# Transformer block: causal attention, two layer norms, gated feed-forward with integer weights

A Trainium2 kernel in raw Bass for eight cores, and a series of changes to it. Each change is traced through the code, then its result is given.

Each of eight cores takes one of two sets of query rows of a sequence, and a `role` register selects the instruction streams that `programs(r)` builds for it. `Plan` fixes the order on three engines: `plan.pe` lists projections, scores, products, transposes and network matmuls, `plan.act` the Exp, Silu and norm functions, and `plan.dve` the evictions, masks and norms. Scores go to three PSUM pairs `ps_s[m % 3]`, Exp fills eleven `PT` slots, and the products accumulate in `ps_o`. SBUF regions are reused by hand-placed addresses, so `y1`, `hT` and `wd_sb` lie over bytes whose last readers are done. Counting semaphores such as `sem_ev`, `sem_exp`, `sem_mask` and `sem_o` order the engines, and each DMA adds 16 to its semaphore.

## The inputs

The reference program's inputs, by name, type and shape, before any split over the cores:

~~~text
L0_attn_x: float32 [4, 4096, 1024]
L0_attn_Wq: float32 [16, 1024, 64]
L0_attn_bq: float32 [16, 64]
L0_attn_Wk: float32 [16, 1024, 64]
L0_attn_bk: float32 [16, 64]
L0_attn_Wv: float32 [16, 1024, 64]
L0_attn_bv: float32 [16, 64]
L0_attn_Wo: float32 [1024, 1024]
L0_attn_bo: float32 [1024]
L0_ffn_w_gate: int32 [3072, 1024]
L0_ffn_w_up: int32 [3072, 1024]
L0_ffn_w_down: int32 [1024, 3072]
~~~

## The kernel

This version passes the check below.

~~~python
import itertools
import numpy as np
import ml_dtypes
from contextlib import ExitStack
import concourse.bass as bass
import concourse.mybir as mybir
from concourse.bass_utils import run_bass_kernel_spmd
F32 = mybir.dt.float32
BF16 = mybir.dt.bfloat16
I32 = mybir.dt.int32
AF = mybir.ActivationFunctionType
ALU = mybir.AluOpType
SEQ, EMB, NHEAD, DHEAD, HID = 4096, 1024, 16, 64, 3072
NPAIR, NEC, NHC = 8, 8, 24
NTC = SEQ // 128
NQ = 2176
SCALE = 0.125
FS2 = 1.0 / (127.0 * 127.0)
EPS = 1e-5
NSLOT = 11
STEP = 2
LAG = 16
PROJECTED = 7
NROWS = 7
SBUF0 = 16512
KB = 1024
class Role:
    def __init__(self, rows, sets, parts, ny2):
        self.rows = rows
        self.n = sum(b - a for a, b in rows)
        self.keys = max(b for _, b in rows)
        self.chunks = self.keys // 128
        self.xblocks = [(k, min(512, self.keys - k)) for k in range(0, self.keys, 512)]
        self.blocks = []
        self.spans = []
        q0 = 0
        for a, b in rows:
            self.blocks += [(q0 + r - a, min(256, b - r), r // 128) for r in range(a, b, 256)]
            self.spans += [(q0 + r - a, min(512, b - r)) for r in range(a, b, 512)]
            q0 += b - a
        self.sets = sets
        self.nset = sum(sets)
        self.parts = parts
        self.ny2 = ny2
    def key(self, q):
        for a, b in self.rows:
            if q < b - a:
                return a + q
            q -= b - a
ROLES = (Role(((768, 2944),), (9, 8), (384, 512), 3),
         Role(((0, 768), (2944, 4096)), (8, 7), (512, 448), 4))
class Plan:
    SCORES, PRODUCTS, CHANGE, EXP, MASK, EVICT, DIVIDE = 1, 0.28, 0.5, 4.7, 1.5, 5, 6
    def __init__(self, role):
        self.role = role
        self.quarters = []
        self.block_end = []
        for p in range(NPAIR):
            for b, (_, n, k0) in enumerate(role.blocks):
                for kc in range(k0 + n // 128):
                    for qt in range(max(kc - k0, 0), n // 128):
                        self.quarters.append((p, b, kc, qt))
                self.block_end.append(len(self.quarters) - 1)
        n = len(self.quarters)
        self.tiles = [range(h, min(h + 4, n)) for h in range(0, n, 4)]
        self.steps = -(-len(self.tiles) // STEP)
        self.masked = {}
        self.for_scores = {}
        self.for_products = {}
        self.need = {}
        for h, (p, b, kc, qt) in enumerate(self.quarters):
            if self.diagonal(h):
                self.masked.setdefault(h // 4, len(self.masked))
            span = b if p == 0 else max(j for j, (q0, _) in enumerate(role.spans) if q0 <= role.blocks[b][0])
            for u in (('K', p, kc // 4), ('Q', p, span)):
                if u not in self.need:
                    self.for_scores.setdefault(h, []).append(u)
                    self.need[u] = h // (4 * STEP)
            u = ('V', p // 2, kc // 2)
            if u not in self.need:
                self.for_products.setdefault(h, []).append(u)
                self.need[u] = h // (4 * STEP) + 1
        self.units = []
        self.unit_no = {}
        self.bank = []
        self.before = []
        self.last_in = [None] * 3
        self.pe = []
        self.act = []
        self.dve = []
        self.waves = []
        self.pass_end = []
        q0 = 0
        for half, part in enumerate(role.parts):
            q1 = q0 + 128 * role.sets[half]
            parts = range(q0, q1, part)
            early = range(4) if half == 0 else range(0)
            for q in parts:
                self.waves += [(half * NHC + i, q, part) for i in early]
            for i in range(len(early), NHC):
                self.waves += [(half * NHC + i, q, part) for q in parts]
            self.pass_end.append(len(self.waves) - 1)
            q0 = q1
        first = self._first_units()
        for i, u in enumerate(first):
            self._unit(*u, bank=i % 3)
        self.nfirst = len(first)
        self._attention()
        self._network()
    def size(self, u):
        if u[0] == 'K':
            return self.role.xblocks[u[2]][1] // 64
        if u[0] == 'Q':
            return self.q_rows(u)[1] // 64
        if u[0] == 'V':
            return 4 * len(self.v_chunks(u))
        return dict(W=8, Y=24, T=2)[u[0]]
    def q_rows(self, u):
        return self.role.blocks[u[2]][:2] if u[1] == 0 else self.role.spans[u[2]]
    def v_chunks(self, u):
        return range(2 * u[2], min(2 * u[2] + 2, self.role.chunks))
    def diagonal(self, h):
        _, b, kc, qt = self.quarters[h]
        return kc == self.role.blocks[b][2] + qt
    def _first_units(self):
        if self.role is ROLES[0]:
            return [('K', 0, 0), ('V', 0, 0), ('V', 0, 1), ('K', 0, 1), ('Q', 0, 0), ('V', 0, 2), ('V', 0, 3)]
        out = []
        for i in range(7):
            out += [('K', 0, i), ('V', 0, 2 * i), ('V', 0, 2 * i + 1)]
            if i == 1:
                out += [('Q', 0, 0), ('Q', 0, 1)]
            if i == 2:
                out += [('Q', 0, 2), ('K', 1, 0), ('K', 1, 1)]
            if i > 2:
                out += [('K', 1, i - 1)]
        return out + [('Q', 0, 3)]
    def _attention(self):
        n, nb = len(self.tiles), len(self.role.blocks)
        shares = self._shares()
        norms = {}
        todo = []
        clock = act = 0
        exp_end = {}
        exp_ready = {}
        bank_free = o_free = 0
        ready = []
        for g in range(self.steps):
            here = range(STEP * g, min(STEP * g + STEP, n))
            begin = max(clock, exp_end.get(STEP * g - 3, 0))
            for m in here:
                clock = max(clock, exp_end.get(m - 3, 0)) + self.SCORES
                act = exp_end[m] = max(act, clock) + self.EXP
                self.pe.append(('S', m))
                self.act.append(('X', m))
                exp_ready[m] = act + 1
                if m in self.masked:
                    todo.append((act, ('M', m)))
                    exp_ready[m] += self.MASK * sum(self.diagonal(h) for h in self.tiles[m])
            for qt in norms.get(g - 1, ()):
                self.act.append(('R', qt))
                todo.append((act + 3, ('N', qt)))
            clock += self.CHANGE
            for m in range(max(STEP * g - STEP, 0), STEP * g):
                ready += self.tiles[m]
            queue = list(shares.get(g, ()))
            while queue or ready and (clock < begin + STEP * self.EXP or len(ready) > LAG):
                may_u = queue and (queue[0][1] > 0 or clock >= bank_free)
                p_time = 0
                if ready:
                    p_time = exp_ready[ready[0] // 4]
                    if self._first(ready[0]):
                        p_time = max(p_time, o_free)
                may_p = ready and clock >= p_time
                border = any(self._first(h) for h in ready[1:])
                if not may_u and not may_p:
                    if not queue and self._first(ready[0]) and g < self.steps - 1:
                        break
                    clock = min(([bank_free] if queue else []) + ([p_time] if ready else []))
                elif may_u and not (may_p and border):
                    u, first, last = queue.pop(0)
                    if first == 0:
                        self._new(*u)
                        done = self.quarters[ready[0]] if ready else self.quarters[4 * STEP * g]
                        assert u[0] != 'V' or done[0] >= 2 * u[1] - 2, u
                        assert u[0] != 'W' or ('O', nb * 7 + u[1] // 2) in self.pe, u
                    no = self.unit_no[u]
                    self.pe.append(('U', (no, first, last)))
                    clock += last - first
                    if last == self.size(u):
                        todo.append((clock, ('E', no)))
                        bank_free = clock + self.EVICT
                        if u[0] == 'W' and u[2] == 1:
                            norms.setdefault(g, []).append(u[1])
                else:
                    h = ready.pop(0)
                    block = self._products(h)
                    clock += self.PRODUCTS
                    if block is not None:
                        todo.append((clock, ('D', block)))
                        o_free = clock + self.DIVIDE
            clock += self.CHANGE
        self.late_p = ready + [h for m in here for h in self.tiles[m]]
        self.dve += [what for _, what in sorted(todo, key=lambda x: x[0])]
        done = {what for what in self.dve if what[0] == 'N'}
        self.late = [qt for g in sorted(norms) for qt in norms[g] if ('N', qt) not in done]
    def _first(self, h):
        return self.quarters[h][2:] == (0, 0)
    def _products(self, h):
        self.pe.append(('P', h))
        if h not in self.block_end:
            return None
        block = self.block_end.index(h)
        if block:
            self.pe.append(('O', block - 1))
        return block
    def _shares(self):
        out = {}
        nb = len(self.role.blocks)
        def last_step(p):
            return self.block_end[nb * p + nb - 1] // (4 * STEP)
        units = []
        for u, need in self.need.items():
            if u in self.unit_no:
                continue
            kind, a, i = u
            first = 0
            if kind in 'KQ' and a >= 2:
                first = last_step(a - 2)
            elif kind == 'V' and a >= 2:
                first = last_step(2 * a - 3) + 5
            units.append((first, need, u))
        begin = last_step(NPAIR - 2) + PROJECTED
        units = [(first, min(need, begin), u) for first, need, u in units]
        self._spread(out, sorted(units, key=lambda x: x[1]), range(begin))
        rows = []
        for qt in range(NROWS):
            first = self.block_end[nb * (NPAIR - 1) + qt // 2 + 1] // (4 * STEP) + 5
            rows += [(first, self.steps, ('W', qt, 0)), (first, self.steps, ('W', qt, 1))]
            if qt:
                rows.append((first, self.steps, ('T', qt - 1)))
        self._spread(out, rows, range(begin, self.steps))
        return out
    def _spread(self, out, units, steps):
        units = list(units)
        flow = [self.size(u) for _, _, u in units]
        left = 0
        needs = [need for _, need, _ in units]
        now, done = None, 0
        for g in steps:
            here = out[g] = []
            total, rate = 0, 0.0
            for need, size in zip(needs, flow):
                total += size
                rate = max(rate, total / max(need - g, 1))
            left += rate
            for k, size in enumerate(flow):
                part = min(size, rate)
                flow[k] -= part
                rate -= part
            while now or units:
                must = (now or units[0])[1] <= g + 1
                if not now:
                    may = [x for x in units if x[0] <= g]
                    if not may or left < 2 and not must:
                        break
                    now = may[0]
                    units.remove(now)
                size = self.size(now[2])
                share = size - done if must or left >= size - done - 2.5 or size < 8 else 4
                here.append((now[2], done, done + share))
                done += share
                left -= share
                if done < size:
                    break
                assert g < now[1], (g, now)
                now, done = None, 0
                if left < 8 and not (units and units[0][1] <= g + 1):
                    break
        assert not units and not now
    def _waves(self, *ws):
        for w in ws:
            self.pe.append(('G', w))
            self.act.append(('G', w))
            self.dve.append(('H', w))
    def _network(self):
        role, nb = self.role, len(self.block_end)
        ring = itertools.cycle((0, 2, 1))
        def unit(*u):
            self._unit(*u, bank=next(ring))
        unit('W', NROWS, 0)
        for h in self.late_p:
            block = self._products(h)
            if block is not None:
                self.dve.append(('D', block))
        for qt in self.late:
            if ('R', qt) not in self.act:
                self.act.append(('R', qt))
            self.dve.append(('N', qt))
        w = 0
        for qt in range(NROWS, role.nset):
            if qt > NROWS:
                unit('T', qt - 2)
                unit('W', qt, 0)
                self.dve.append(('N', qt - 1))
            unit('W', qt, 1)
            if qt == NROWS + 1:
                self.pe.append(('O', nb - 1))
                self.dve.append(('B', nb - 1))
            self._waves(w)
            self.act.append(('R', qt))
            w += 1
        unit('T', role.nset - 2)
        self.dve.append(('N', role.nset - 1))
        self._waves(w)
        unit('T', role.nset - 1)
        w += 1
        q0 = 0
        for half in range(2):
            self._waves(*range(w, self.pass_end[half] + 1))
            w = self.pass_end[half] + 1
            for qt in range(q0, q0 + role.sets[half]):
                unit('Y', qt, 0)
                if qt > q0:
                    self.dve.append(('N', role.nset + qt - 1))
                unit('Y', qt, 1)
                self.act.append(('R', role.nset + qt))
            self.dve.append(('N', role.nset + qt))
            q0 += role.sets[half]
    def _new(self, *unit, bank=0):
        no = self.unit_no[unit] = len(self.units)
        self.units.append(unit)
        self.bank.append(bank)
        self.before.append(self.last_in[bank])
        self.last_in[bank] = no
        return no
    def _unit(self, *unit, bank=0):
        u = self._new(*unit, bank=bank)
        self.pe.append(('U', (u, 0, self.size(unit))))
        self.dve.append(('E', u))
    def done(self, *unit):
        return self.unit_no[unit] + 1
    def all_done(self, kind, a):
        return max(no for no, u in enumerate(self.units) if u[:2] == (kind, a)) + 1
def build():
    nc = bass.Bass("TRN2", target_bir_lowering=False)
    es = ExitStack()
    d = {}
    for name, shape, dt in [
        ('x', (8, 128, NEC, 512), F32), ('xq', (NQ, EMB), F32),
        ('wq', (NPAIR, 128, NEC, 128), F32), ('wk', (NPAIR, 128, NEC, 128), F32),
        ('wv', (4, 128, NEC, 256), F32), ('wo', (128, NPAIR, EMB), F32),
        ('bq', (128, NPAIR), F32), ('bk', (128, NPAIR), F32),
        ('bo', (128, EMB), F32), ('bv', (128, NPAIR), F32),
        ('wg', (NHC, 128, NEC, 128), I32), ('wu', (NHC, 128, NEC, 128), I32),
        ('wd', (128, NHC, EMB), I32),
        ('mk', (128, 128), BF16), ('ident', (128, 128), BF16), ('role', (1, 1), I32),
    ]:
        d[name] = nc.dram_tensor(name, list(shape), dt, kind="ExternalInput").ap()
    y = nc.dram_tensor('y', [NQ, EMB], F32, kind="ExternalOutput").ap()
    es.enter_context(nc.sbuf_tensor('arena', [128, 207 * KB], mybir.dt.uint8))
    ps_s = [es.enter_context(nc.psum_tensor(f'ps_s{i}', [128, 2, 512], F32)) for i in range(3)]
    ps_u = es.enter_context(nc.psum_tensor('ps_u', [128, 512], F32))
    bank_o = es.enter_context(nc.psum_tensor('bank_o', [128, 512], F32))
    ps_o = bank_o[:, 0:260].rearrange("p (q h f) -> p q h f", q=2, h=2)
    ps_t = bank_o[:, 260:388].bitcast(BF16)
    unit_banks = [ps_u[:], ps_s[2][:, 0, :], ps_s[2][:, 1, :]]
    def sem(name):
        return es.enter_context(nc.semaphore(name))
    sem_const = sem('sem_const')
    sem_preset = sem('sem_preset')
    sem_x0 = [sem(f'sem_x0{i}') for i in range(4)]
    sem_xin = [None] + [sem(f'sem_xin{i}') for i in range(1, 8)]
    sem_wk = [sem(f'sem_wk{i}') for i in range(2)]
    sem_wq = [sem(f'sem_wq{i}') for i in range(2)]
    sem_wv = [sem(f'sem_wv{i}') for i in range(2)]
    sem_wo = sem('sem_wo')
    sem_wgu = [sem(f'sem_wgu{i}') for i in range(4)]
    sem_wd = sem('sem_wd')
    sem_bo = [sem(f'sem_bo{i}') for i in range(12)]
    sem_xq = [sem(f'sem_xq{i}') for i in range(12)]
    sem_unit = sem('sem_unit')
    sem_ev = sem('sem_ev')
    sem_s = sem('sem_s')
    sem_exp = sem('sem_exp')
    sem_mask = sem('sem_mask')
    sem_pv = sem('sem_pv')
    sem_block = sem('sem_block')
    sem_rec = sem('sem_rec')
    sem_o = sem('sem_o')
    sem_tr = sem('sem_tr')
    sem_ot = sem('sem_ot')
    sem_bn = sem('sem_bn')
    sem_mv = sem('sem_mv')
    sem_ln = sem('sem_ln')
    sem_rs = sem('sem_rs')
    sem_n = sem('sem_n')
    sem_g = sem('sem_g')
    sem_u = sem('sem_u')
    sem_silu = sem('sem_silu')
    sem_h = sem('sem_h')
    sem_y = [sem(f'sem_y{i}') for i in range(4)]
    def place(name, kb, shape, dt):
        return nc.alloc_sbuf_tensor_at(name, list(shape), dt, offset=SBUF0 + int(kb * KB))
    wgb = place('wgb', 80, [128, 4, NEC, 128], BF16)
    wub = place('wub', 88, [128, 4, NEC, 128], BF16)
    V2 = place('V2', 96, [128, 2, NTC, 4, 65], BF16)
    wo_sb = place('wo_sb', 96, [128, NPAIR, EMB], BF16)
    wq_sb = place('wq_sb', 152.5, [128, 2, NEC, 128], BF16)
    wk_sb = place('wk_sb', 156.5, [128, 2, NEC, 128], BF16)
    wv_sb = place('wv_sb', 160.5, [128, 2, NEC, 256], BF16)
    xq_sb = [place(f'xq_sb{i}', kb, [128, EMB], F32)
             for i, kb in enumerate((160.5, 164.5, 191.5, 195.5, 199.5, 64, 68, 72, 76, 52, 56, 60))]
    PT = place('PT', 168.5, [128, NSLOT, 2, 512], BF16)
    o_nat = place('o_nat', 190.5, [128, 2, 2, 128], BF16)
    gs = place('gs', 203.5, [128, 2, 512], BF16)
    ident = place('ident_sb', 206, [128, 128], BF16)
    mask_sb = place('mask_sb', 206.25, [128, 128], BF16)
    rec = place('rec', 206.5, [128, 2, 2, 2], F32)
    bv_sb = place('bv_sb', 206.65625, [128, NPAIR], F32)
    bq_sb = place('bq_sb', 206.6875, [128, NPAIR], F32)
    bk_sb = place('bk_sb', 206.71875, [128, NPAIR], F32)
    eps_sb = place('eps_sb', 206.75, [128, 1], F32)
    st = place('st', 206.78125, [128, 2, 2, 6], F32)
    mv = place('mv', 206.875, [128, 2, 2], F32)
    ln_sb = place('ln_sb', 206.90625, [128, 2, 1], F32)
    rs = place('rs', 206.9375, [128, 2, 1], F32)
    consts = [('bq', bq_sb), ('bk', bk_sb), ('bv', bv_sb), ('mk', mask_sb), ('ident', ident)]
    def programs(r):
        role = ROLES[r]
        plan = Plan(role)
        nq, ny2, nblock = role.n, role.ny2, len(role.blocks)
        ntile = len(plan.tiles)
        rows_pass = 128 * max(role.sets)
        def place(name, kb, shape, dt):
            return nc.alloc_sbuf_tensor_at(f'{name}_{r}', list(shape), dt, offset=SBUF0 + int(kb * KB))
        o_allT = place('o_allT', 0, [128, NPAIR, nq], BF16)
        x1T = place('x1T', 0, [128, NEC, nq], BF16)
        xT = place('xT', (34, 32)[r], [128, NEC, role.keys], BF16)
        x1 = place('x1', (34, 32)[r], [128, role.nset, EMB], BF16)
        y2 = place('y2', (68, 64)[r], [128, ny2, EMB], F32)
        y1 = place('y1', (124, 129)[r], [128, 2, (1280, EMB)[r]], F32)[:, :, 0:EMB]
        hT = place('hT', 96, [128, NHC, rows_pass], BF16)
        K2T = place('K2T', 129, [128, 2, role.keys], BF16)
        Q2T = place('Q2T', (140.5, 145)[r], [128, 2, nq], BF16)
        wd_sb = place('wd_sb', (150, 144)[r], [128, NHC, EMB], BF16)
        def hslot(hc):
            return (hc + 8) % NHC
        def pass_row(q):
            return q if q < 128 * role.sets[0] else q - 128 * role.sets[0]
        def xq_slot(qt):
            return qt if qt < 12 else qt - 8
        def block_rows(b):
            return b // nblock, *role.blocks[b % nblock][:2]
        def sync_program(sp):
            for qt in range(role.nset):
                if qt < 2:
                    sp.wait_ge(sem_unit, plan.all_done('V', 3))
                elif qt == 5:
                    sp.wait_ge(sem_unit, plan.all_done('K', 7))
                    sp.wait_ge(sem_unit, plan.all_done('Q', 7))
                elif qt >= 12:
                    sp.wait_ge(sem_ev, plan.done('W', xq_slot(qt), 1))
                sp.dma_start(xq_sb[xq_slot(qt)][:], d['bo']).then_inc(sem_bo[xq_slot(qt)], 16)
            for j in range(role.nset):
                sp.wait_ge(sem_n, role.nset + j + 1)
                sp.dma_start(y[j * 128:(j + 1) * 128], y2[:, j % ny2]).then_inc(sem_y[j % ny2], 16)
            for i in range(ny2):
                sp.wait_ge(sem_y[i], 16 * len(range(i, role.nset, ny2)))
        def gpsimd_program(pool):
            def load_qk(p):
                if p >= 2:
                    pool.wait_ge(sem_unit, plan.all_done('K', p - 2))
                    pool.wait_ge(sem_unit, plan.all_done('Q', p - 2))
                pool.dma_start(wk_sb[:, p % 2], d['wk'][p]).then_inc(sem_wk[p % 2], 16)
                pool.dma_start(wq_sb[:, p % 2], d['wq'][p]).then_inc(sem_wq[p % 2], 16)
            def load_v(g):
                if g >= 2:
                    pool.wait_ge(sem_unit, plan.all_done('V', g - 2))
                pool.dma_start(wv_sb[:, g % 2], d['wv'][g]).then_inc(sem_wv[g % 2], 16)
            def load_x(b):
                k, n = role.xblocks[b]
                pool.dma_start(xT[:, :, k:k + n], d['x'][b][:, :, 0:n]).then_inc(sem_xin[b], 16)
            def add_rows(qt):
                slot = xq_slot(qt)
                pool.wait_ge(sem_bo[slot], 16 * (qt // 12 + 1))
                pool.dma_start(xq_sb[slot][:], d['xq'][qt * 128:(qt + 1) * 128],
                               accum_op=ALU.add).then_inc(sem_xq[slot], 16)
            def load_gu(i):
                if i >= 4:
                    pool.wait_ge(sem_u, max(w for w, x in enumerate(plan.waves) if x[0] == i - 4) + 1)
                hc = i % NHC
                pool.dma_start(wgb[:, i % 4], d['wg'][hc]).then_inc(sem_wgu[i % 4], 16)
                pool.dma_start(wub[:, i % 4], d['wu'][hc]).then_inc(sem_wgu[i % 4], 16)
            for i in range(4):
                ecs = slice(2 * i, 2 * i + 2)
                pool.dma_start(xT[:, ecs, 0:512], d['x'][0][:, ecs, :]).then_inc(sem_x0[i], 16)
            load_v(0)
            pool.dma_start(wq_sb[:, 0], d['wq'][0]).then_inc(sem_wq[0], 16)
            load_x(1)
            if r == 1:
                load_x(2)
                load_qk(1)
            else:
                load_x(2)
            for a in range(2):
                pool.memset(V2[:, a, :, :, 64:65], 1.0).then_inc(sem_preset, 1)
            for b in range(3, len(role.xblocks)):
                load_x(b)
            if r == 0:
                load_qk(1)
            load_v(1)
            load_qk(2)
            load_v(2)
            load_qk(3)
            load_v(3)
            for p in range(4, NPAIR):
                load_qk(p)
            pool.wait_ge(sem_pv, plan.block_end[nblock * 6 - 1] // 4 + 1)
            pool.dma_start(wo_sb[:], d['wo']).then_inc(sem_wo, 16)
            for qt in range(5):
                add_rows(qt)
            pool.wait_ge(sem_unit, plan.all_done('K', 7))
            pool.wait_ge(sem_unit, plan.all_done('Q', 7))
            for i in range(4):
                load_gu(i)
            for qt in range(5, role.nset):
                add_rows(qt)
            def load_wd(c):
                pool.dma_start(wd_sb[:, 4 * c:4 * c + 4], d['wd'][:, 4 * c:4 * c + 4]).then_inc(sem_wd, 16)
            pool.wait_ge(sem_pv, ntile)
            for c in range(3):
                load_wd(c)
            pool.wait_ge(sem_tr, NPAIR * nblock)
            load_gu(4)
            for c in range(3, 6):
                load_wd(c)
                load_gu(2 + c)
            for i in range(8, 2 * NHC):
                load_gu(i)
        def tensor_program(pe):
            def project(unit, ps, first, last):
                kind, a, i = unit
                size = plan.size(unit)
                if kind == 'K':
                    if first == 0:
                        pe.wait_ge(sem_wk[a % 2], 16 * (a // 2 + 1))
                        if a == 0 and i:
                            pe.wait_ge(sem_xin[i], 16)
                    k, n = role.xblocks[i]
                    for ec in range(NEC * first // size, NEC * last // size):
                        if a == 0 and i == 0 and ec % 2 == 0:
                            pe.wait_ge(sem_x0[ec // 2], 16)
                        inst = pe.matmul(ps[:, 0:n], wk_sb[:, a % 2, ec, :], xT[:, ec, k:k + n],
                                         start=(ec == 0), stop=(ec == NEC - 1))
                elif kind == 'Q':
                    q0, n = plan.q_rows(unit)
                    k = role.key(q0)
                    if first == 0:
                        pe.wait_ge(sem_wq[a % 2], 16 * (a // 2 + 1))
                        if a == 0 and k + n > 512:
                            pe.wait_ge(sem_xin[(k + n - 1) // 512], 16)
                    for ec in range(NEC * first // size, NEC * last // size):
                        inst = pe.matmul(ps[:, 0:n], wq_sb[:, a % 2, ec, :], xT[:, ec, k:k + n],
                                         start=(ec == 0), stop=(ec == NEC - 1))
                else:
                    if first == 0:
                        pe.wait_ge(sem_wv[a % 2], 16 * (a // 2 + 1))
                    for j in range(2 * first, 2 * last):
                        h, ec = j // NEC, j % NEC
                        c = 2 * i + h
                        inst = pe.matmul(ps[:, h * 256:(h + 1) * 256],
                                         xT[:, ec, c * 128:(c + 1) * 128],
                                         wv_sb[:, a % 2, ec, :],
                                         start=(ec == 0), stop=(ec == NEC - 1))
                return inst
            def rows_out(unit, ps, first, last):
                _, qt, half = unit
                if first == 0:
                    pe.wait_ge(sem_wo, 16)
                    pe.wait_ge(sem_ot, nblock * 7 + qt // 2 + 1)
                for hdc in range(first, last):
                    inst = pe.matmul(ps, o_allT[:, hdc, qt * 128:(qt + 1) * 128],
                                     wo_sb[:, hdc, half * 512:(half + 1) * 512],
                                     start=(hdc == 0), stop=(hdc == NPAIR - 1))
                return inst
            def block_out(b):
                if b == 0:
                    pe.wait_ge(sem_const, 16 * len(consts))
                pe.wait_ge(sem_o, b + 1)
                for i in range(block_rows(b)[2] // 128):
                    inst = pe.transpose(ps_t[:, i * 128:(i + 1) * 128], o_nat[:, b % 2, i, :], ident[:])
                inst.then_inc(sem_tr, 1)
            def transposed(qt, ps):
                pe.wait_ge(sem_n, qt + 1)
                out = ps.bitcast(BF16).rearrange("p (e k) -> p e k", k=128)
                for ec in range(NEC):
                    inst = pe.transpose(out[:, ec, :], x1[:, qt, ec * 128:(ec + 1) * 128], ident[:])
                return inst
            def down(unit, ps):
                _, qt, half = unit
                if qt == 0 and half == 0:
                    pe.wait_ge(sem_wd, 16 * 6)
                if half == 0:
                    last = max(w for w, (i, q, n) in enumerate(plan.waves)
                               if q <= 128 * qt + 127 < q + n and i % NHC == NHC - 1)
                    pe.wait_ge(sem_h, last + 1)
                q = pass_row(128 * qt)
                for hc in range(NHC):
                    inst = pe.matmul(ps, hT[:, hslot(hc), q:q + 128],
                                     wd_sb[:, hc, half * 512:(half + 1) * 512],
                                     start=(hc == 0), stop=(hc == NHC - 1))
                return inst
            def scores(m):
                if m >= 3:
                    pe.wait_ge(sem_exp, m - 2)
                elif m == 2:
                    pe.wait_ge(sem_ev, plan.nfirst)
                h = plan.tiles[m][0]
                while h <= plan.tiles[m][-1]:
                    p, b, kc, qt = plan.quarters[h]
                    n = 2 if h < plan.tiles[m][-1] and plan.quarters[h + 1][:3] == (p, b, kc) else 1
                    for k in range(n):
                        for u in plan.for_scores.get(h + k, ()):
                            pe.wait_ge(sem_ev, plan.done(*u))
                    c, q = 128 * (h % 4), role.blocks[b][0] + 128 * qt
                    for i in range(2):
                        rows = slice(64 * i, 64 * i + 64)
                        inst = pe.matmul(ps_s[m % 3][:, i, c:c + 128 * n],
                                         K2T[rows, p % 2, kc * 128:(kc + 1) * 128],
                                         Q2T[rows, p % 2, q:q + 128 * n],
                                         start=True, stop=True, tile_position=(64 * i, 0))
                    h += n
                inst.then_inc(sem_s, 1)
            def products(h):
                p, b, kc, qt = plan.quarters[h]
                m = h // 4
                if h == 0:
                    pe.wait_ge(sem_preset, 3)
                if h and kc == 0 and qt == 0:
                    pe.wait_ge(sem_o, nblock * p + b)
                for u in plan.for_products.get(h, ()):
                    pe.wait_ge(sem_ev, plan.done(*u))
                if plan.diagonal(h):
                    pe.wait_ge(sem_mask, plan.masked[m] + 1)
                else:
                    pe.wait_ge(sem_exp, m + 1)
                c = 128 * (h % 4)
                for k in range(2):
                    inst = pe.matmul(ps_o[:, qt, k, :], PT[:, m % NSLOT, k, c:c + 128],
                                     V2[:, (p // 2) % 2, kc, 2 * (p % 2) + k, :],
                                     start=(kc == 0 and qt == 0 and k == 0),
                                     stop=plan.diagonal(h), skip_group_check=True)
                if h == plan.block_end[0]:
                    inst.then_inc(sem_block, 1)
                if h == plan.tiles[m][-1]:
                    inst.then_inc(sem_pv, 1)
            def wave(w):
                i, q, n = plan.waves[w]
                hc = i % NHC
                if w == 0:
                    pe.wait_ge(sem_exp, ntile)
                if w == min(k for k, x in enumerate(plan.waves) if x[0] == i):
                    pe.wait_ge(sem_wgu[i % 4], 32 * (i // 4 + 1))
                if hc == 0:
                    pe.wait_ge(sem_ev, plan.done('T', (q + n - 1) // 128))
                if w >= 2:
                    pe.wait_ge(sem_silu, w - 1)
                for ec in range(NEC):
                    inst = pe.matmul(ps_s[w % 2][:, 0, 0:n], wgb[:, i % 4, ec, :], x1T[:, ec, q:q + n],
                                     start=(ec == 0), stop=(ec == NEC - 1))
                inst.then_inc(sem_g, 1)
                if w >= 2:
                    pe.wait_ge(sem_h, w - 1)
                for ec in range(NEC):
                    inst = pe.matmul(ps_s[w % 2][:, 1, 0:n], wub[:, i % 4, ec, :], x1T[:, ec, q:q + n],
                                     start=(ec == 0), stop=(ec == NEC - 1))
                inst.then_inc(sem_u, 1)
            for what, no in plan.pe:
                if what == 'U':
                    no, first, last = no
                    unit, ps = plan.units[no], unit_banks[plan.bank[no]]
                    if first == 0 and plan.before[no] is not None:
                        pe.wait_ge(sem_ev, plan.before[no] + 1)
                    if first == 0 and plan.bank[no] and no >= plan.nfirst:
                        pe.wait_ge(sem_exp, ntile)
                    if unit[0] == 'W':
                        inst = rows_out(unit, ps, first, last)
                    elif unit[0] == 'T':
                        inst = transposed(unit[1], ps)
                    elif unit[0] == 'Y':
                        inst = down(unit, ps)
                    else:
                        inst = project(unit, ps, first, last)
                    if last == plan.size(unit):
                        inst.then_inc(sem_unit, 1)
                elif what == 'S':
                    scores(no)
                elif what == 'P':
                    products(no)
                elif what == 'O':
                    block_out(no)
                else:
                    wave(no)
        def scalar_program(act):
            act.wait_ge(sem_preset, 3)
            for what, no in plan.act:
                if what == 'X':
                    act.wait_ge(sem_s, no + 1)
                    if no >= NSLOT:
                        act.wait_ge(sem_pv, no - NSLOT + 1)
                    act.activation(PT[:, no % NSLOT], ps_s[no % 3][:], AF.Exp,
                                   scale=SCALE).then_inc(sem_exp, 1)
                elif what == 'R':
                    act.wait_ge(sem_mv, no + 1)
                    act.activation(ln_sb[:, no % 2], mv[:, no % 2, 1:2], AF.Ln,
                                   bias=eps_sb[:]).then_inc(sem_ln, 1)
                    act.wait_ge(sem_ln, no + 1)
                    act.activation(rs[:, no % 2], ln_sb[:, no % 2], AF.Exp,
                                   scale=-0.5).then_inc(sem_rs, 1)
                else:
                    act.wait_ge(sem_g, no + 1)
                    if no >= 2:
                        act.wait_ge(sem_h, no - 1)
                    n = plan.waves[no][2]
                    act.activation(gs[:, no % 2, 0:n], ps_s[no % 2][:, 0, 0:n], AF.Silu,
                                   scale=1.0 / 127.0).then_inc(sem_silu, 1)
        def vector_program(dve):
            def project(unit, ps):
                kind, a, i = unit
                if kind == 'K':
                    k, n = role.xblocks[i]
                    dve.tensor_scalar(K2T[:, a % 2, k:k + n], ps[:, 0:n],
                                      bk_sb[:, a:a + 1], None, ALU.add).then_inc(sem_ev, 1)
                elif kind == 'Q':
                    q, n = plan.q_rows(unit)
                    dve.tensor_scalar(Q2T[:, a % 2, q:q + n], ps[:, 0:n],
                                      bq_sb[:, a:a + 1], None, ALU.add).then_inc(sem_ev, 1)
                else:
                    c = plan.v_chunks(unit)
                    dve.tensor_copy(V2[:, a % 2, c[0]:c[-1] + 1, :, 0:64],
                                    ps[:, 0:256 * len(c)].rearrange("p (c h f) -> p c h f", h=4, f=64)
                                    ).then_inc(sem_ev, 1)
            def rows_in(b):
                dve.wait_ge(sem_tr, b + 1)
                p, q, n = block_rows(b)
                dve.tensor_scalar(o_allT[:, p, q:q + n], ps_t[:, 0:n], bv_sb[:, p:p + 1], None,
                                  ALU.add).then_inc(sem_ot, 1)
            def normalised(b):
                if b:
                    dve.wait_ge(sem_tr, b)
                else:
                    dve.wait_ge(sem_block, 1)
                n = block_rows(b)[2] // 128
                dve.reciprocal(rec[:, b % 2, 0:n], ps_o[:, 0:n, :, 64]).then_inc(sem_rec, 1)
                if b:
                    rows_in(b - 1)
                dve.wait_ge(sem_rec, b + 1)
                dve.tensor_mul(o_nat[:, b % 2, 0:n].rearrange("p q (h f) -> p q h f", f=64),
                               ps_o[:, 0:n, :, 0:64],
                               rec[:, b % 2, 0:n].unsqueeze(3).broadcast_to([128, n, 2, 64])).then_inc(sem_o, 1)
            def statistics(row, half, norm):
                dve.bn_stats(st[:, norm % 2, half, :], row).then_inc(sem_bn, 1)
                if half == 1:
                    dve.wait_ge(sem_bn, 2 * norm + 2)
                    dve.bn_aggr(mv[:, norm % 2, :], st[:, norm % 2]).then_inc(sem_mv, 1)
            def rows_out(unit, ps, no):
                _, qt, half = unit
                cols = slice(half * 512, (half + 1) * 512)
                if half == 0:
                    dve.wait_ge(sem_xq[xq_slot(qt)], 16 * (qt // 12 + 1))
                    if qt >= 2:
                        dve.wait_ge(sem_n, qt - 1)
                dve.tensor_add(y1[:, qt % 2, cols], ps, xq_sb[xq_slot(qt)][:, cols]).then_inc(sem_ev, 1)
                dve.wait_ge(sem_ev, no + 1)
                statistics(y1[:, qt % 2, cols], half, qt)
            def down(unit, ps, no):
                _, qt, half = unit
                cols = slice(half * 512, (half + 1) * 512)
                if half == 0 and qt >= ny2:
                    dve.wait_ge(sem_y[qt % ny2], 16 * (qt // ny2))
                dve.scalar_tensor_tensor(y2[:, qt % ny2, cols], ps, FS2, x1[:, qt, cols],
                                         ALU.mult, ALU.add).then_inc(sem_ev, 1)
                dve.wait_ge(sem_ev, no + 1)
                statistics(y2[:, qt % ny2, cols], half, role.nset + qt)
            dve.wait_ge(sem_const, 16 * len(consts))
            for what, no in plan.dve:
                if what == 'E':
                    unit, ps = plan.units[no], unit_banks[plan.bank[no]]
                    dve.wait_ge(sem_unit, no + 1)
                    if unit[0] == 'W':
                        rows_out(unit, ps, no)
                    elif unit[0] == 'T':
                        qt = unit[1]
                        dve.tensor_copy(x1T[:, :, qt * 128:(qt + 1) * 128],
                                        ps.bitcast(BF16).rearrange("p (e k) -> p e k", k=128)
                                        ).then_inc(sem_ev, 1)
                    elif unit[0] == 'Y':
                        down(unit, ps, no)
                    else:
                        project(unit, ps)
                elif what == 'M':
                    dve.wait_ge(sem_exp, no + 1)
                    for h in plan.tiles[no]:
                        if plan.diagonal(h):
                            c = 128 * (h % 4)
                            part = PT[:, no % NSLOT, :, c:c + 128]
                            inst = dve.tensor_mul(part, part, mask_sb[:].unsqueeze(1).broadcast_to([128, 2, 128]))
                    inst.then_inc(sem_mask, 1)
                elif what == 'D':
                    normalised(no)
                elif what == 'B':
                    rows_in(no)
                elif what == 'N':
                    dve.wait_ge(sem_rs, no + 1)
                    if no < role.nset:
                        src, dst = y1[:, no % 2], x1[:, no]
                    else:
                        src = dst = y2[:, (no - role.nset) % ny2]
                    dve.tensor_scalar(dst, src, mv[:, no % 2, 0:1], rs[:, no % 2],
                                      ALU.subtract, ALU.mult).then_inc(sem_n, 1)
                else:
                    i, q, n = plan.waves[no]
                    dve.wait_ge(sem_u, no + 1)
                    dve.wait_ge(sem_silu, no + 1)
                    if no == plan.pass_end[0] + 1:
                        dve.wait_ge(sem_unit, plan.done('Y', role.sets[0] - 1, 1))
                    q = pass_row(q)
                    dve.tensor_mul(hT[:, hslot(i % NHC), q:q + n], ps_s[no % 2][:, 1, 0:n],
                                   gs[:, no % 2, 0:n]).then_inc(sem_h, 1)
        return sync_program, gpsimd_program, tensor_program, scalar_program, vector_program
    roles = [programs(r) for r in range(2)]
    with nc.Block() as block:
        @block.sync
        def _(sp):
            for name, dst in consts:
                sp.dma_start(dst[:], d[name]).then_inc(sem_const, 16)
            role = sp.alloc_register('role_sp')
            sp.reg_load(role, d['role'][0:1, 0:1])
            with sp.If_eq(role, 0):
                roles[0][0](sp)
            with sp.Else():
                roles[1][0](sp)
        @block.gpsimd
        def _(pool):
            pool.dma_start(wk_sb[:, 0], d['wk'][0]).then_inc(sem_wk[0], 16)
            pool.memset(eps_sb[:], EPS).then_inc(sem_preset, 1)
            role = pool.alloc_register('role_pool')
            pool.reg_load(role, d['role'][0:1, 0:1])
            with pool.If_eq(role, 0):
                roles[0][1](pool)
            with pool.Else():
                roles[1][1](pool)
        @block.tensor
        def _(pe):
            role = pe.alloc_register('role_pe')
            pe.reg_load(role, d['role'][0:1, 0:1])
            with pe.If_eq(role, 0):
                roles[0][2](pe)
            with pe.Else():
                roles[1][2](pe)
        @block.scalar
        def _(act):
            role = act.alloc_register('role_act')
            act.reg_load(role, d['role'][0:1, 0:1])
            with act.If_eq(role, 0):
                roles[0][3](act)
            with act.Else():
                roles[1][3](act)
        @block.vector
        def _(dve):
            role = dve.alloc_register('role_dve')
            dve.reg_load(role, d['role'][0:1, 0:1])
            with dve.If_eq(role, 0):
                roles[0][4](dve)
            with dve.Else():
                roles[1][4](dve)
    es.close()
    return nc
def _prep_shared(inp):
    bf = ml_dtypes.bfloat16
    Wq = np.asarray(inp['L0_attn_Wq'], np.float32)
    Wk = np.asarray(inp['L0_attn_Wk'], np.float32)
    Wv = np.asarray(inp['L0_attn_Wv'], np.float32)
    Wo = np.asarray(inp['L0_attn_Wo'], np.float32)
    bq = np.asarray(inp['L0_attn_bq'], np.float32)
    bk = np.asarray(inp['L0_attn_bk'], np.float32)
    bv = np.asarray(inp['L0_attn_bv'], np.float32)
    bo = np.asarray(inp['L0_attn_bo'], np.float32)
    wg = np.asarray(inp['L0_ffn_w_gate'], np.int32)
    wu = np.asarray(inp['L0_ffn_w_up'], np.int32)
    wd = np.asarray(inp['L0_ffn_w_down'], np.int32)
    def qk_tiles(W):
        fm = np.ascontiguousarray(np.transpose(W, (1, 0, 2)).reshape(EMB, EMB))
        out = np.empty((NPAIR, 128, NEC, 128), np.float32)
        for p in range(NPAIR):
            blk = fm[:, 128 * p:128 * (p + 1)]
            out[p] = blk.reshape(NEC, 128, 128).transpose(1, 0, 2)
        return np.ascontiguousarray(out)
    sh = {}
    sh['wq'] = qk_tiles(Wq)
    sh['wk'] = qk_tiles(Wk)
    vfm = np.transpose(Wv, (1, 0, 2)).reshape(EMB, EMB)
    v1 = vfm.reshape(NEC, 128, EMB).transpose(1, 0, 2)
    sh['wv'] = np.ascontiguousarray(
        v1.reshape(128, NEC, 4, 256).transpose(2, 0, 1, 3))
    sh['wo'] = np.ascontiguousarray(Wo.reshape(NPAIR, 128, EMB).transpose(1, 0, 2))
    sh['bq'] = np.ascontiguousarray(bq.reshape(NPAIR, 128).T)
    sh['bk'] = np.ascontiguousarray(bk.reshape(NPAIR, 128).T)
    sh['bo'] = np.ascontiguousarray(np.broadcast_to(bo.reshape(1, EMB), (128, EMB)))
    sh['bv'] = np.ascontiguousarray(bv.reshape(NPAIR, 128).T)
    sh['wg'] = np.ascontiguousarray(
        wg.reshape(NHC, 128, NEC, 128).transpose(0, 3, 2, 1))
    sh['wu'] = np.ascontiguousarray(
        wu.reshape(NHC, 128, NEC, 128).transpose(0, 3, 2, 1))
    sh['wd'] = np.ascontiguousarray(wd.T.reshape(NHC, 128, EMB).transpose(1, 0, 2))
    sh['ident'] = np.eye(128, dtype=bf)
    sh['mk'] = np.triu(np.ones((128, 128), bf))
    return sh
def own_rows(r):
    return np.concatenate([np.arange(a, b) for a, b in ROLES[r].rows])
def kernel(**inputs):
    inp = {k: np.asarray(v) for k, v in inputs.items()}
    x = np.asarray(inp['L0_attn_x'], np.float32)
    sh = _prep_shared(inp)
    in_maps = []
    for c in range(8):
        s, r = c // 2, c % 2
        rows = own_rows(r)
        m = dict(sh)
        m['x'] = np.ascontiguousarray(
            x[s].reshape(8, 512, NEC, 128).transpose(0, 3, 2, 1))
        m['xq'] = np.zeros((NQ, EMB), np.float32)
        m['xq'][:len(rows)] = x[s][rows]
        m['role'] = np.full((1, 1), r, np.int32)
        in_maps.append(m)
    nc = build()
    res = run_bass_kernel_spmd(nc, in_maps, core_ids=list(range(8)))
    out = np.empty((4, SEQ, EMB), np.float32)
    for c in range(8):
        rows = own_rows(c % 2)
        out[c // 2, rows] = np.asarray(res.results[c]['y'])[:len(rows)]
    return out
~~~

## The check

Each version is built for the chip and then run in the instruction-level simulator with its race detector on. The run must end, and the outputs must be finite and agree with the reference within bounds. A version can fail by a data race (a PSUM bank conflict among them), a semaphore race, a deadlock, NaN or inf, wrong values, a read of memory that it has not written, or a refusal by the build. The simulator fills memory that was never written with NaN and refuses most reads of bytes that still belong to an earlier tile.

## Change 1, to the kernel above

~~~diff
--- before.py
+++ after.py
@@ -82,6 +82,7 @@
                 self.need[u] = h // (4 * STEP) + 1
         self.units = []
         self.unit_no = {}
+        self.first_of = set()
         self.bank = []
         self.before = []
         self.last_in = [None] * 3
@@ -329,6 +330,8 @@
             q0 += role.sets[half]
     def _new(self, *unit, bank=0):
         no = self.unit_no[unit] = len(self.units)
+        if unit[:2] not in {u[:2] for u in self.units}:
+            self.first_of.add(unit)
         self.units.append(unit)
         self.bank.append(bank)
         self.before.append(self.last_in[bank])
@@ -539,12 +542,14 @@
             for i in range(8, 2 * NHC):
                 load_gu(i)
         def tensor_program(pe):
+            seen_exp = seen_ev = seen_o = seen_ot = 0
             def project(unit, ps, first, last):
                 kind, a, i = unit
                 size = plan.size(unit)
                 if kind == 'K':
                     if first == 0:
-                        pe.wait_ge(sem_wk[a % 2], 16 * (a // 2 + 1))
+                        if unit in plan.first_of:
+                            pe.wait_ge(sem_wk[a % 2], 16 * (a // 2 + 1))
                         if a == 0 and i:
                             pe.wait_ge(sem_xin[i], 16)
                     k, n = role.xblocks[i]
@@ -557,14 +562,15 @@
                     q0, n = plan.q_rows(unit)
                     k = role.key(q0)
                     if first == 0:
-                        pe.wait_ge(sem_wq[a % 2], 16 * (a // 2 + 1))
+                        if unit in plan.first_of:
+                            pe.wait_ge(sem_wq[a % 2], 16 * (a // 2 + 1))
                         if a == 0 and k + n > 512:
                             pe.wait_ge(sem_xin[(k + n - 1) // 512], 16)
                     for ec in range(NEC * first // size, NEC * last // size):
                         inst = pe.matmul(ps[:, 0:n], wq_sb[:, a % 2, ec, :], xT[:, ec, k:k + n],
                                          start=(ec == 0), stop=(ec == NEC - 1))
                 else:
-                    if first == 0:
+                    if first == 0 and unit in plan.first_of:
                         pe.wait_ge(sem_wv[a % 2], 16 * (a // 2 + 1))
                     for j in range(2 * first, 2 * last):
                         h, ec = j // NEC, j % NEC
@@ -575,19 +581,25 @@
                                          start=(ec == 0), stop=(ec == NEC - 1))
                 return inst
             def rows_out(unit, ps, first, last):
+                nonlocal seen_ot
                 _, qt, half = unit
-                if first == 0:
+                if unit == ('W', 0, 0):
                     pe.wait_ge(sem_wo, 16)
-                    pe.wait_ge(sem_ot, nblock * 7 + qt // 2 + 1)
+                if nblock * 7 + qt // 2 + 1 > seen_ot:
+                    seen_ot = nblock * 7 + qt // 2 + 1
+                    pe.wait_ge(sem_ot, seen_ot)
                 for hdc in range(first, last):
                     inst = pe.matmul(ps, o_allT[:, hdc, qt * 128:(qt + 1) * 128],
                                      wo_sb[:, hdc, half * 512:(half + 1) * 512],
                                      start=(hdc == 0), stop=(hdc == NPAIR - 1))
                 return inst
             def block_out(b):
+                nonlocal seen_o
                 if b == 0:
                     pe.wait_ge(sem_const, 16 * len(consts))
-                pe.wait_ge(sem_o, b + 1)
+                if b + 1 > seen_o:
+                    seen_o = b + 1
+                    pe.wait_ge(sem_o, b + 1)
                 for i in range(block_rows(b)[2] // 128):
                     inst = pe.transpose(ps_t[:, i * 128:(i + 1) * 128], o_nat[:, b % 2, i, :], ident[:])
                 inst.then_inc(sem_tr, 1)
@@ -633,17 +645,24 @@
                     h += n
                 inst.then_inc(sem_s, 1)
             def products(h):
+                nonlocal seen_exp, seen_ev, seen_o
                 p, b, kc, qt = plan.quarters[h]
                 m = h // 4
                 if h == 0:
                     pe.wait_ge(sem_preset, 3)
-                if h and kc == 0 and qt == 0:
+                if kc == 0 and qt == 0 and nblock * p + b > seen_o:
+                    seen_o = nblock * p + b
                     pe.wait_ge(sem_o, nblock * p + b)
                 for u in plan.for_products.get(h, ()):
-                    pe.wait_ge(sem_ev, plan.done(*u))
+                    if plan.done(*u) > seen_ev:
+                        seen_ev = plan.done(*u)
+                        pe.wait_ge(sem_ev, plan.done(*u))
                 if plan.diagonal(h):
-                    pe.wait_ge(sem_mask, plan.masked[m] + 1)
-                else:
+                    if not any(plan.diagonal(k) for k in range(4 * m, h)):
+                        seen_exp = max(seen_exp, m + 1)
+                        pe.wait_ge(sem_mask, plan.masked[m] + 1)
+                elif m + 1 > seen_exp:
+                    seen_exp = m + 1
                     pe.wait_ge(sem_exp, m + 1)
                 c = 128 * (h % 4)
                 for k in range(2):
@@ -656,14 +675,16 @@
                 if h == plan.tiles[m][-1]:
                     inst.then_inc(sem_pv, 1)
             def wave(w):
+                nonlocal seen_ev
                 i, q, n = plan.waves[w]
                 hc = i % NHC
                 if w == 0:
                     pe.wait_ge(sem_exp, ntile)
                 if w == min(k for k, x in enumerate(plan.waves) if x[0] == i):
                     pe.wait_ge(sem_wgu[i % 4], 32 * (i // 4 + 1))
-                if hc == 0:
-                    pe.wait_ge(sem_ev, plan.done('T', (q + n - 1) // 128))
+                if hc == 0 and plan.done('T', (q + n - 1) // 128) > seen_ev:
+                    seen_ev = plan.done('T', (q + n - 1) // 128)
+                    pe.wait_ge(sem_ev, seen_ev)
                 if w >= 2:
                     pe.wait_ge(sem_silu, w - 1)
                 for ec in range(NEC):
@@ -680,8 +701,9 @@
                 if what == 'U':
                     no, first, last = no
                     unit, ps = plan.units[no], unit_banks[plan.bank[no]]
-                    if first == 0 and plan.before[no] is not None:
-                        pe.wait_ge(sem_ev, plan.before[no] + 1)
+                    if first == 0 and plan.before[no] is not None and plan.before[no] + 1 > seen_ev:
+                        seen_ev = plan.before[no] + 1
+                        pe.wait_ge(sem_ev, seen_ev)
                     if first == 0 and plan.bank[no] and no >= plan.nfirst:
                         pe.wait_ge(sem_exp, ntile)
                     if unit[0] == 'W':
~~~

The change makes the tensor engine skip waits on weight, `sem_o`, `sem_ot`, `sem_ev`, `sem_exp` and `sem_mask` counts that earlier waits are taken to cover. Two things are to be checked: whether a `sem_mask` wait, beside which `seen_exp` becomes `m + 1`, also orders `products` after the Exp of tile `m`, and whether each unit in `plan.first_of` is the first on the tensor engine to read its weights.

An 'M' entry on the vector engine begins with `dve.wait_ge(sem_exp, no + 1)` and puts one increment of `sem_mask` on its last multiply. `plan.masked` numbers tiles in ascending order, and 'M' entries are sorted by Exp end times that rise with the tile. In role 0, tile 3 holds quarters 12 to 15, of which 12 and 14 are diagonal. Quarter 12 waits for `sem_mask` 1 and sets `seen_exp` to 4; quarters 13 and 15 skip `sem_exp` 4, and 14 skips the same `sem_mask` count. The mask itself waited for `sem_exp` 4, so the order after Exp holds.

`_new` puts a unit into `first_of` when no earlier entry of `self.units` has its `unit[:2]`, and its 'U' entry with `first == 0` is appended to `self.pe` right after. That unit therefore leads its pair or V group on the queue and waits for `16 * (a // 2 + 1)`. Later units read the same slot, which `load_qk` and `load_v` refill only after `all_done`. `('W', 0, 0)` heads the rows in `_shares`, so its `sem_wo` wait stands ahead of every other W unit. The `seen_ev`, `seen_o` and `seen_ot` assignments each stand beside a wait for that count.

Verdict: it passes the check.

Result: the version passed the check.

## Change 2, to the kernel above

~~~diff
--- before.py
+++ after.py
@@ -439,11 +439,35 @@
         xT = place('xT', (34, 32)[r], [128, NEC, role.keys], BF16)
         x1 = place('x1', (34, 32)[r], [128, role.nset, EMB], BF16)
         y2 = place('y2', (68, 64)[r], [128, ny2, EMB], F32)
-        y1 = place('y1', (124, 129)[r], [128, 2, (1280, EMB)[r]], F32)[:, :, 0:EMB]
+        wgb = place('wgb', 80, [128, 4, NEC, 128], BF16)
+        wub = place('wub', 88, [128, 4, NEC, 128], BF16)
+        V2 = place('V2', 96, [128, 2, NTC, 4, 65], BF16)
+        wo_sb = place('wo_sb', 96, [128, NPAIR, EMB], BF16)
         hT = place('hT', 96, [128, NHC, rows_pass], BF16)
         K2T = place('K2T', 129, [128, 2, role.keys], BF16)
+        y1 = place('y1', 129, [128, 2, EMB], F32)
         Q2T = place('Q2T', (140.5, 145)[r], [128, 2, nq], BF16)
         wd_sb = place('wd_sb', (150, 144)[r], [128, NHC, EMB], BF16)
+        wq_sb = place('wq_sb', 152.5, [128, 2, NEC, 128], BF16)
+        wk_sb = place('wk_sb', 156.5, [128, 2, NEC, 128], BF16)
+        wv_sb = place('wv_sb', 160.5, [128, 2, NEC, 256], BF16)
+        xq_sb = [place(f'xq_sb{i}', kb, [128, EMB], F32)
+                 for i, kb in enumerate((160.5, 164.5, 191.5, 195.5, 199.5, 64, 68, 72, 76, 52, 56, 60))]
+        PT = place('PT', 168.5, [128, NSLOT, 2, 512], BF16)
+        o_nat = place('o_nat', 190.5, [128, 2, 2, 128], BF16)
+        gs = place('gs', 203.5, [128, 2, 512], BF16)
+        ident = place('ident_sb', 206, [128, 128], BF16)
+        mask_sb = place('mask_sb', 206.25, [128, 128], BF16)
+        rec = place('rec', 206.5, [128, 2, 2, 2], F32)
+        bv_sb = place('bv_sb', 206.65625, [128, NPAIR], F32)
+        bq_sb = place('bq_sb', 206.6875, [128, NPAIR], F32)
+        bk_sb = place('bk_sb', 206.71875, [128, NPAIR], F32)
+        eps_sb = place('eps_sb', 206.75, [128, 1], F32)
+        st = place('st', 206.78125, [128, 2, 2, 6], F32)
+        mv = place('mv', 206.875, [128, 2, 2], F32)
+        ln_sb = place('ln_sb', 206.90625, [128, 2, 1], F32)
+        rs = place('rs', 206.9375, [128, 2, 1], F32)
+        consts = [('bq', bq_sb), ('bk', bk_sb), ('bv', bv_sb), ('mk', mask_sb), ('ident', ident)]
         def hslot(hc):
             return (hc + 8) % NHC
         def pass_row(q):
@@ -453,6 +477,8 @@
         def block_rows(b):
             return b // nblock, *role.blocks[b % nblock][:2]
         def sync_program(sp):
+            for name, dst in consts:
+                sp.dma_start(dst[:], d[name]).then_inc(sem_const, 16)
             for qt in range(role.nset):
                 if qt < 2:
                     sp.wait_ge(sem_unit, plan.all_done('V', 3))
@@ -492,6 +518,7 @@
                 hc = i % NHC
                 pool.dma_start(wgb[:, i % 4], d['wg'][hc]).then_inc(sem_wgu[i % 4], 16)
                 pool.dma_start(wub[:, i % 4], d['wu'][hc]).then_inc(sem_wgu[i % 4], 16)
+            pool.dma_start(wk_sb[:, 0], d['wk'][0]).then_inc(sem_wk[0], 16)
             for i in range(4):
                 ecs = slice(2 * i, 2 * i + 2)
                 pool.dma_start(xT[:, ecs, 0:512], d['x'][0][:, ecs, :]).then_inc(sem_x0[i], 16)
~~~

The change places the shared SBUF tensors once per role, puts `y1` at 129 KB in both, and adds the constant loads and first `wk` load to the role programs. Two things are to be checked: whether every `sem_const` and `sem_wk[0]` threshold is reached only after the loads it stands for, and whether `y1` is clear of `K2T` bytes still to be read in each role.

`@block.gpsimd` still opens with `pool.dma_start(wk_sb[:, 0], d['wk'][0]).then_inc(sem_wk[0], 16)`, and `gpsimd_program` now holds the same line. Both `wk_sb` lie at 156.5 KB, so two DMAs write the same 2 KB per partition with no wait on `sem_wk[0]` between them. The Trainium skill's page "DMA: Bandwidth & Descriptors" says that one queue does not order two DMAs' writes; this is a write-write race. The bytes are equal, but `sem_wk[0]` reaches 32, pair 2's threshold, before `load_qk(2)` has loaded anything. The constants double too, 160 against 80; SP issues five DMAs before its repeat, Pool one, so Pool's is likely met first.

In role 0 `K2T` spans 129 to 140.5 KB, with pair 7 from 134.75. `y1[:, 1]` now spans 133 to 137, over pair 7's keys 0 to 1151. Row 1's units may start at step 232 of 255, while later blocks' `scores` still read those keys: a second fault, met only in pair 7. In role 1 pair 7 starts at 137, clear of `y1`.

Verdict: it fails with a data race.

Result: the version failed with a data race.

~~~text
RaceCondition: Single-core race (core 0)
WRITE(wk_sb_0_91) without proper synchronization with prior op WRITE(wk_sb_48) that updates sem_wk0 to 16, but this WRITE only waited on sem_wk0 >= 0. Both are SDMA packets (numbered per (queue, engine) ring, over the whole run, in the order their producers registered them): prior is packets on SWDGE queue 0 (qPoolDynamic) engines 0,1,2,3,4,5,6,7,8,9,10,11,12,13,14,15 (#0 on engine 0); current is packets on SWDGE queue 0 (qPoolDynamic) engines 0,1,2,3,4,5,6,7,8,9,10,11,12,13,14,15 (#1 on engine 0): same ring (engine 0), but no packet from #0 up to (not including) #1 carries DMB or WB, and a bi [cut]
[cut]
~~~

## Change 3, on top of change 1

~~~diff
--- before.py
+++ after.py
@@ -548,8 +548,7 @@
                 size = plan.size(unit)
                 if kind == 'K':
                     if first == 0:
-                        if unit in plan.first_of:
-                            pe.wait_ge(sem_wk[a % 2], 16 * (a // 2 + 1))
+                        pe.wait_ge(sem_wk[a % 2], 16 * (a // 2 + 1))
                         if a == 0 and i:
                             pe.wait_ge(sem_xin[i], 16)
                     k, n = role.xblocks[i]
@@ -562,8 +561,7 @@
                     q0, n = plan.q_rows(unit)
                     k = role.key(q0)
                     if first == 0:
-                        if unit in plan.first_of:
-                            pe.wait_ge(sem_wq[a % 2], 16 * (a // 2 + 1))
+                        pe.wait_ge(sem_wq[a % 2], 16 * (a // 2 + 1))
                         if a == 0 and k + n > 512:
                             pe.wait_ge(sem_xin[(k + n - 1) // 512], 16)
                     for ec in range(NEC * first // size, NEC * last // size):
@@ -624,9 +622,12 @@
                                      start=(hc == 0), stop=(hc == NHC - 1))
                 return inst
             def scores(m):
-                if m >= 3:
+                nonlocal seen_exp, seen_ev
+                if m - 2 > seen_exp:
+                    seen_exp = m - 2
                     pe.wait_ge(sem_exp, m - 2)
-                elif m == 2:
+                if m == 2 and plan.nfirst > seen_ev:
+                    seen_ev = plan.nfirst
                     pe.wait_ge(sem_ev, plan.nfirst)
                 h = plan.tiles[m][0]
                 while h <= plan.tiles[m][-1]:
@@ -634,7 +635,9 @@
                     n = 2 if h < plan.tiles[m][-1] and plan.quarters[h + 1][:3] == (p, b, kc) else 1
                     for k in range(n):
                         for u in plan.for_scores.get(h + k, ()):
-                            pe.wait_ge(sem_ev, plan.done(*u))
+                            if plan.done(*u) > seen_ev:
+                                seen_ev = plan.done(*u)
+                                pe.wait_ge(sem_ev, plan.done(*u))
                     c, q = 128 * (h % 4), role.blocks[b][0] + 128 * qt
                     for i in range(2):
                         rows = slice(64 * i, 64 * i + 64)
~~~

The change restores the weight waits of every K and Q unit and lets `scores` skip `sem_exp` and `sem_ev` waits through `seen_exp` and `seen_ev`. Two things are to be checked: whether `seen_exp >= m - 2` ensures that the Exp of tile `m - 3` has finished reading `ps_s[m % 3]`, and whether `seen_ev` is at no point above the highest `sem_ev` count already waited for on the tensor engine.

Exp entries run in tile order; each reads `ps_s[no % 3]` and adds 1 to `sem_exp` on completion, so a count of `m - 2` covers tiles 0 to `m - 3`. `seen_exp` rises beside a `sem_exp` wait of the same value in `scores` and in `products`, or beside the `sem_mask` wait. The mask of tile `m` is multiplied after `dve.wait_ge(sem_exp, no + 1)`, so that third path also implies `sem_exp` at `m + 1`. Every skipped wait in `scores` is thus already met, and the bank's former tile has been read. Tile 2 has no former tile; its bank held early units, which the `plan.nfirst` test covers.

`seen_ev` starts at 0 in each call of `tensor_program`, one call per role branch. Two lines in `scores`, one in `products`, one in `wave` and one in the unit loop raise it, each followed by a `sem_ev` wait for that value. The single loop over `plan.pe` emits them in queue order, so a skipped count is no higher than one waited for ahead. The restored K and Q waits repeat thresholds that the pair's first unit has met.

Verdict: it passes the check.

Result: the version passed the check.

## Change 4, on top of change 3

~~~diff
--- before.py
+++ after.py
@@ -548,7 +548,8 @@
                 size = plan.size(unit)
                 if kind == 'K':
                     if first == 0:
-                        pe.wait_ge(sem_wk[a % 2], 16 * (a // 2 + 1))
+                        if unit in plan.first_of:
+                            pe.wait_ge(sem_wk[a % 2], 16 * (a // 2 + 1))
                         if a == 0 and i:
                             pe.wait_ge(sem_xin[i], 16)
                     k, n = role.xblocks[i]
@@ -561,7 +562,8 @@
                     q0, n = plan.q_rows(unit)
                     k = role.key(q0)
                     if first == 0:
-                        pe.wait_ge(sem_wq[a % 2], 16 * (a // 2 + 1))
+                        if unit in plan.first_of:
+                            pe.wait_ge(sem_wq[a % 2], 16 * (a // 2 + 1))
                         if a == 0 and k + n > 512:
                             pe.wait_ge(sem_xin[(k + n - 1) // 512], 16)
                     for ec in range(NEC * first // size, NEC * last // size):
@@ -685,9 +687,8 @@
                     pe.wait_ge(sem_exp, ntile)
                 if w == min(k for k, x in enumerate(plan.waves) if x[0] == i):
                     pe.wait_ge(sem_wgu[i % 4], 32 * (i // 4 + 1))
-                if hc == 0 and plan.done('T', (q + n - 1) // 128) > seen_ev:
-                    seen_ev = plan.done('T', (q + n - 1) // 128)
-                    pe.wait_ge(sem_ev, seen_ev)
+                if hc == 0:
+                    pe.wait_ge(sem_ev, plan.done('T', (q + n - 1) // 128))
                 if w >= 2:
                     pe.wait_ge(sem_silu, w - 1)
                 for ec in range(NEC):
@@ -704,9 +705,8 @@
                 if what == 'U':
                     no, first, last = no
                     unit, ps = plan.units[no], unit_banks[plan.bank[no]]
-                    if first == 0 and plan.before[no] is not None and plan.before[no] + 1 > seen_ev:
-                        seen_ev = plan.before[no] + 1
-                        pe.wait_ge(sem_ev, seen_ev)
+                    if first == 0 and plan.before[no] is not None:
+                        pe.wait_ge(sem_ev, plan.before[no] + 1)
                     if first == 0 and plan.bank[no] and no >= plan.nfirst:
                         pe.wait_ge(sem_exp, ntile)
                     if unit[0] == 'W':
~~~

The change limits K and Q weight waits to units in `plan.first_of` and frees the `sem_ev` waits in `wave` and before units from the `seen_ev` test, without updating `seen_ev`. Two things are to be checked: whether the first K and Q unit of each pair on the tensor engine is the one in `plan.first_of`, and whether every `sem_ev` wait still skipped through `seen_ev` is covered by an earlier one.

`_new` numbers units as their entries with `first == 0` go into `self.pe`, and adds to `first_of` the first one with a given kind and pair. In role 1 `_first_units` lists `('K', 1, 0)` ahead of `('K', 1, 1)`, so it carries the wait for `sem_wk[1]` at 16. The pair's other K units read the same slot, and `load_qk(3)` refills it only after `all_done` of K and Q for pair 1. The `sem_xin` waits stand outside the new condition and still guard each block of `xT` after block 0, which `sem_x0` guards. The leading unit of each pair is thus the one that waits.

Three lines still raise `seen_ev`: two in `scores` and one in `products`, each beside a wait for the same value. Skips of `sem_ev` waits remain only in those two functions, and a skipped count is at most the last value waited for there. The waits in `wave` and in the unit loop leave `seen_ev` lower than it might be, which only adds waits. Their counts, `plan.done('T', ...)` and `plan.before[no] + 1`, belong to units whose matmuls or transposes stand ahead on the same queue, and the kernel above has both waits in the same form, so each count is reached.

Verdict: it passes the check.

Result: the version passed the check.
